# A change to a kernel

A Trainium2 kernel in raw Bass. Each change is traced through the code before it is run; then its result is given, and at the end why.

## The kernel

This version passes the check below. Parts that the changes do not touch are left out, as marked.

~~~python
from contextlib import ExitStack
import numpy as np
import concourse.bass as bass
from concourse import mybir
ALU = mybir.AluOpType
ACT = mybir.ActivationFunctionType
F32 = mybir.dt.float32
BF16 = mybir.dt.bfloat16
I32 = mybir.dt.int32
AX_X = mybir.AxisListType.X
C = 32
IMG = 64
PAD = IMG + 2
N = IMG * IMG
TAPS = 3
DD = C * TAPS * TAPS
E = DD // 2
HEADS = 8
DH = E // HEADS
SPLIT = 4
SPAN = N // SPLIT
SCALE = DH ** -0.5
P = 128
BANK = 512
ROWS = BANK // IMG
CHUNKS = N // BANK
KT = SPAN // P
TQ = 3 * C
MT = 3 * E // 4
VA = 2 * DH
PROD = 6 * DH
PROW = PROD + 3
QB = SPAN // 4
EK = E // 2
LN_EPS = 1e-5
GN_EPS = 1e-5
NEG = -1.0
LEAD = 10
# ... lines 39 to 41 left out
START = 128
FAR = START + 2 * 64
MAGIC = 1597463007.0
def constants():
# ... lines 46 to 49 left out
    quad_sum = (p[:, None] % 32 == np.arange(32)[None, :]).astype(np.float32)
    hid_sum = np.zeros((P, 8, 32), np.float32)
    for m in range(8):
        hid_sum[p, m, 4 * m + p // 32] = 1.0
    ident = np.eye(P, dtype=np.float32)
# ... lines 55 to 65 left out
class Chain:
    def __init__(self, eng, sem, base):
        self.eng, self.sem, self.base, self.n = eng, sem, base, 0
    def link(self, ins):
        self.n += 1
        ins.then_inc(self.sem, 1)
        self.eng.wait_ge(self.sem, self.base + self.n)
def preact_block(nc, LAYERS, B, x, ln_g, ln_b, wr, br, wqkv, we, conv_w, conv_b,
                 w1, b1, w2, b2, bias, k, out):
    UNITS = LAYERS * B
    UN = UNITS * HEADS
    with ExitStack() as ctx:
        def sb(name, shape, dt=F32):
            return ctx.enter_context(nc.sbuf_tensor(name, shape, dt))
        def sem(name):
            return ctx.enter_context(nc.semaphore(name))
# ... lines 82 to 94 left out
        quad_sum = sb("quad_sum_s", [P, 32])
        hid_sum = sb("hid_sum_s", [P, 256])
        ident = sb("ident_s", [P, P])
# ... lines 98 to 119 left out
        st = sb("st", [P, 8])
        var = sb("var", [P, 4])
        guess = sb("guess", [P, 2, 4])
        nw = sb("nw", [P, 2, 4])
        D = sb("D", [P, 4, P])
        rstd = sb("rstd", [P, BANK])
# ... lines 126 to 131 left out
        Q6 = sb("Q6", [PROW, 2, N], BF16)
        K6 = sb("K6", [PROW, 2, N], BF16)
        Vh = sb("Vh", [P, 2, KT, 32])
        Pt = sb("Pt", [P, 4, SPAN])
        mxs = sb("mxs", [P, 2, 2, 16])
        nm = sb("nm", [P, 16])
        cres = sb("cres", [P, 16])
        cparts = sb("cparts", [P, 2, 8, 16], BF16)
        cT = sb("cT", [48, 2, P], BF16)
        Osb = sb("Osb", [P, 2, QB])
        rden = sb("rden", [P, 8])
        rrep = sb("rrep", [P, 8, 32])
# ... lines 144 to 148 left out
        def bank(name):
            return ctx.enter_context(nc.psum_tensor(name, [P, BANK], F32))
        score = [bank("score0"), bank("score1")]
        two = ctx.enter_context(nc.psum_tensor("two", [P, 2, BANK], F32))
        wsum = bank("wsum")
        misc = bank("misc")
        aux = [bank("aux0"), bank("aux1")]
# ... lines 156 to 168 left out
        stat_ready = csem("stat_ready")
        pre_step = csem("pre_step")
        rb_ready = csem("rb_ready")
# ... lines 172 to 181 left out
        qk_in = [[csem(f"qk_in{par}_{s}") for s in range(SPLIT)] for par in range(2)]
        p1_ready = csem("p1_ready")
        max_done = csem("max_done")
        c_step = csem("c_step")
# ... lines 186 to 188 left out
        p2_ready = csem("p2_ready")
        exp_done = csem("exp_done")
        pv_done = csem("pv_done")
        vh_ready = csem("vh_ready")
        o_evac = csem("o_evac")
        den_ready = csem("den_ready")
        rec_done = csem("rec_done")
# ... lines 196 to 199 left out
        we_in = csem("we_in")
# ... lines 201 to 205 left out
        tail_act, tail_u = csem("tail_act"), csem("tail_u")
        h_ready, h_act = csem("h_ready"), csem("h_act")
        g_ready, y_done = csem("g_ready"), csem("y_done")
        z_ready, z_sb, f_ready = csem("z_ready"), csem("z_sb"), csem("f_ready")
# ... lines 210 to 218 stand in the diff
            for j in range(4):
                side = tile[32 * j:32 * j + 32, :].rearrange("p (g n) -> p g n", g=2)
                if load:
                    eng.dma_start(side, pieces[j]).then_inc(s, 16)
                else:
                    eng.dma_start(pieces[j], side).then_inc(s, 16)
        def taps(c, i):
            return T3[:, :, :].rearrange("p y x -> p (y x)")[:, bass.ds((c * ROWS + i) * IMG, BANK)]
        def steps(eng, step, between=lambda: None):
            step(0, 0, 0, True, False, first=True)
            step(1, 0, 1, True, False)
            with eng.Fori(1, LEAD // 2) as r:
                step(2 * r, r, 0, True, False)
# ... lines 232 to 244 left out
        def _(sp):
# ... lines 246 to 250 left out
            sp.dma_start(imgA[0:EK, 0:DD], ln_g.to_broadcast([EK, DD])).then_inc(consts_in, 16)
            sp.dma_start(imgA[0:EK, BANK:BANK + DD], ln_b.to_broadcast([EK, DD])).then_inc(consts_in, 16)
# ... lines 253 to 313 left out
            def load_qk(n, par, s):
                sp.wait_ge(p2_ready, START + 64 * n + 16 * s - 112)
# ... lines 316 to 322 left out
                sp.dma_start(Q6[0:3 * DH, par, tok], q[0:1].to_broadcast([3, DH, SPAN])).then_inc(qk_in[par][s], 16)
                sp.dma_start(Q6[3 * DH:5 * DH, par, tok], q[1:2].to_broadcast([2, DH, SPAN])).then_inc(qk_in[par][s], 16)
                sp.dma_start(Q6[5 * DH:6 * DH, par, tok], q[2]).then_inc(qk_in[par][s], 16)
                sp.dma_start(K6[0:3 * DH, par, tok], kk[0:3]).then_inc(qk_in[par][s], 16)
                sp.dma_start(K6[3 * DH:5 * DH, par, tok], kk[0:2]).then_inc(qk_in[par][s], 16)
                sp.dma_start(K6[5 * DH:6 * DH, par, tok], kk[0]).then_inc(qk_in[par][s], 16)
            def store_c(n, par, half):
                sp.wait_ge(ct_ready, START + 2 * n + half + 1)
                for a in range(3):
                    sp.dma_start(
                        Q6[PROD + a:PROD + a + 1, par, half * 2 * SPAN:(half + 1) * 2 * SPAN]
                        .rearrange("o (k n) -> o k n", k=16),
                        cT[16 * a:16 * a + 16, half, :]).then_inc(c_stored[half], 16)
# ... lines 336 to 355 left out
            def load_we(m):
                sp.wait_ge(fold_ready, START + m)
                sp.nop(nofuse=True)
                sp.dma_start(wes[:, :], we[m // (CHUNKS * B)]).then_inc(we_in, 16)
# ... lines 360 to 379 left out
            def step(n, r, par, pre, post, first=False, nxt=True, ahead=True):
# ... lines 381 to 387 left out
                for s in range(SPLIT):
# ... lines 389 to 392 left out
                    if post and s == 1:
                        sp.wait_ge(post_in[1 - par], START + 80 * (r - LEAD // 2 + par + 1))
# ... lines 395 to 399 left out
                    if pre and s == 2:
                        for i in range(SPLIT):
                            sp.wait_ge(qk_in[1 - par][i], START + 96 * (r + par + 1))
                        sp.nop(nofuse=True)
                        store_part(g, 0)
                    if pre and s == 3:
                        store_part(g, 1)
                        store_part(g, 2)
                if post:
                    store_new(m)
            steps(sp, step, between=lambda: load_fold(0, 0))
            store_o(UN - 1, 1, SPLIT - 1)
# ... lines 412 to 424 stand in the diff
                for dj in range(TAPS):
                    sp.dma_start(T3[C * dj:C * dj + C, :, :],
                                 t_pad[b + UNITS, :, :, dj:dj + IMG]).then_inc(tail_in, 16)
                for gh in range(2):
                    for j in range(4):
                        y = (4 * gh + j) * ROWS + 1
                        sp.dma_start(imgA[32 * j:32 * j + 32, gh * BANK:(gh + 1) * BANK]
# ... lines 432 to 435 left out
                sp.nop(nofuse=True)
# ... lines 437 to 446 left out
                with sp.Fori(0, CHUNKS) as c:
                    g = b * CHUNKS + c
                    tok = bass.ds(c * BANK, BANK)
                    sp.dma_start(imgA[0:32, 0:BANK], x1_img[b][:, tok]).then_inc(x1_in, 16)
                    sp.wait_ge(o_done, START + g + 1)
                    sp.nop(nofuse=True)
                    sp.dma_start(out[b][:, tok], imgA[0:32, BANK:2 * BANK]).then_inc(out_stored, 16)
# ... lines 454 to 456 left out
        def _(pe):
            mm = pe.matmul
# ... lines 459 to 462 left out
            for L in range(LAYERS):
                pe.wait_ge(wprep, 14 * (L + 1))
                for i in range(3):
                    pe.wait_ge(wprep_out, 4 * L + i // 2)
                    for a in range(2):
                        last = mm(two[0:TQ, i % 2, 0:3 * E], wr_v[:, a, i * TQ:(i + 1) * TQ], wq_v[:, a, :],
                                  start=(a == 0), stop=(a == 1))
                    last.then_inc(wprep_pe, 1)
                for t in range(4):
                    for a in range(2):
                        last = mm(misc[0:MT, t:t + 1], wq_v[:, a, t * MT:(t + 1) * MT], col[0:EK, 4 + a:5 + a],
                                  start=(a == 0), stop=(a == 1), skip_group_check=True)
                last.then_inc(wprep_pe, 1)
            with pe.Fori(0, B) as b:
                for i in range(2):
                    pe.wait_ge(gn_step, START + 6 * b + (1 if i == 0 else 4))
                    mm(misc[:, i:i + 1], gn_mean[:, :], col[:, i:i + 1], start=True, stop=True).then_inc(gn_pe, 1)
            def stats(g, folded):
# ... lines 481 to 483 left out
                for i in range(2):
                    for j in range(4):
                        last = mm(aux[0][:, 4 * i + j:4 * i + j + 1],
                                  vsum[:, i, 2 * j:2 * j + 2, :].rearrange("p y x -> p (y x)"), mean_w[:, :],
                                  start=True, stop=True)
                last.then_inc(stat_ready, 1)
            def spread_rstd(g):
                pe.wait_ge(pre_step, START + 14 * (g + 1))
                mm(aux[1][:, :], ones[:, :], D[:, :, :].rearrange("p j n -> p (j n)"),
                   start=True, stop=True).then_inc(rb_ready, 1)
            def qkv(g, par, t, i):
# ... lines 495 to 500 stand in the diff
                        pe.wait_ge(qn_ready, START + 4 * g + t - 1)
                last = mm(aux[t % 2][0:MT, :], wc[:, i * 3 * E + t * MT:i * 3 * E + (t + 1) * MT],
                          T3c[:, par, i:i + ROWS, :].rearrange("p y x -> p (y x)"), start=(i == 0), stop=(i == 2))
                if i == 2:
                    last.then_inc(qkv_ready, 1)
            def turn_v(g, a2):
                pe.wait_ge(act_split, START + 5 * g + 5)
                pe.wait_ge(qn_ready, START + 4 * g + 3 + a2)
                for a in range(2 * a2, 2 * a2 + 2):
                    o = (a % 2) * E
                    pe.transpose(aux[a2][:, o + VA:o + E], vrow[:, 1, a * P:(a + 1) * P], ident[0:MT, 0:MT])
# ... lines 512 to 520 stand in the diff
                lo, hi = (18 * part) // 4, (18 * (part + 1)) // 4
                for tap in range(lo, hi):
                    a, i, jj = tap // 9, tap % 9 // 3, tap % 3
                    for j in range(4):
                        y = 2 * j + 2 - i
                        last = mm(aux[0][32 * j:32 * j + 32, 0:2 * IMG], wes[:, tap * 32:(tap + 1) * 32],
# ... lines 527 to 557 stand in the diff
                pe.wait_ge(ct_ready, START + turned)
                for i in range(2):
                    last = mm(misc[:, 4 * i:4 * i + 4], Osb[:, s % 2, i * P:(i + 1) * P], den_pick[:, :],
                              start=True, stop=True)
                last.then_inc(den_ready, 1)
            def spread_den(w):
                pe.wait_ge(rec_done, START + 2 * w + 2)
                for i in range(2):
                    last = mm(misc[:, P + i * P:2 * P + i * P],
                              rrep[:, 4 * i:4 * i + 4, :].rearrange("p j k -> p (j k)"),
                              ident[:, :], start=True, stop=True)
                last.then_inc(bc_ready, 1)
            def turn_c(n, half, normed):
                pe.wait_ge(c_step, START + 5 * (2 * n + half + 1))
                pe.wait_ge(ct_ready, START + 2 * n + half)
                pe.wait_ge(on_done, START + normed)
                pe.transpose(misc[:, BANK - P // 2:BANK].bitcast(BF16),
                             cparts[:, half, :, :].rearrange("p a k -> p (a k)"), identb[:, :]).then_inc(tr_ready, 1)
            with pe.Fori(0, LEAD // 2) as r:
                for par in range(2):
# ... lines 578 to 580 left out
                    for t in range(4):
                        for i in range(3):
                            qkv(g, par, t, i)
                    turn_v(g, 0)
                    turn_v(g, 1)
# ... lines 586 to 592 stand in the diff
                g, m = n + LEAD, n - LEAD
                folded = m if post else 0
                for s in range(SPLIT):
                    if s % 2 == 0:
                        pe.wait_ge(c_stored[s // 2], START + 48 * (n + 1))
                    if nxt:
# ... lines 599 to 611 stand in the diff
                            turn_c(n + 1, 0, 4 * n + 1)
                        if i == 4 and (s or not first):
                            den(4 * n + s - 1, (s - 1) % SPLIT, 2 * n + 2 + (1 if s >= 2 and nxt else 0))
                        if i == 6 and (s or not first):
                            spread_den(4 * n + s - 1)
# ... lines 617 to 638 stand in the diff
                    for i in range(TAPS):
                        for j in range(4):
                            y = (4 * gh + j) * ROWS + i
                            last = mm(two[32 * j:32 * j + 32, gh, :], cw[:, i * 32:(i + 1) * 32],
                                      T3[:, y:y + ROWS, :], start=(i == 0), stop=(i == 2))
                last.then_inc(tail_pe, 1)
                for i in range(2):
                    pe.wait_ge(tail_step, START + 12 * b + (7 if i == 0 else 10))
                    mm(misc[:, i:i + 1], gn_mean[:, :], col[:, i:i + 1], start=True, stop=True).then_inc(tail_pe, 1)
                pe.wait_ge(tail_u, START + 176 * (b + 1))
                pe.nop(nofuse=True)
                with pe.Fori(0, CHUNKS) as c:
                    g = b * CHUNKS + c
                    pe.wait_ge(h_act, START + g)
# ... lines 653 to 679 stand in the diff
                act.wait_ge(gn_step, START + 6 * b + 5)
                act.activation(col[:, 3:4], col[:, 2:3], ACT.Sqrt).then_inc(gn_act, 1)
            def take_rstd(g):
                act.wait_ge(rb_ready, START + g + 1)
                act.wait_ge(qn_ready, START + 4 * g)
                act.activation(rstd[:, :], aux[1][:, :], ACT.Copy).then_inc(rstd_done, 1)
            def high_part(g, t):
                act.wait_ge(qn_ready, START + 4 * g + t + 1)
                act.wait_ge(part_stored[t], START + 16 * g)
                act.activation(parts[:, t, 0, :], qn[:, t, :], ACT.Identity, bias=cq[:, t:t + 1]).then_inc(act_split, 1)
            def value_rows(g, t):
                act.wait_ge(qn_ready, START + 4 * g + t + 1)
                act.wait_ge(vt_ready, START + 2 * g)
                rows = VA if t == 2 else MT
                act.activation(vrow[0:rows, t - 2, :], qn[0:rows, t, :], ACT.Identity,
                               bias=cq[0:rows, t:t + 1]).then_inc(act_split, 1)
            def take_v(g, a2):
                act.wait_ge(vt_ready, START + 2 * g + a2 + 1)
                act.activation(Vall[:, bass.ds((g % VRING) * 4 + 2 * a2, 2), :].rearrange("p k e -> p (k e)"),
                               aux[a2][:, 0:2 * E], ACT.Copy).then_inc(vt_used, 1)
            def exps(n, s, kt):
                act.wait_ge(pv_done, START + 32 * n + 8 * s + kt - 3)
                for i in range(2):
                    act.wait_ge(p2_ready, START + 64 * n + 2 * (8 * s + kt) + i + 1)
                    act.activation(Pt[:, kt % 4, i * BANK:(i + 1) * BANK], score[i][:, :],
                                   ACT.Exp, scale=SCALE).then_inc(exp_done, 1)
            def take_o(w, s):
                act.wait_ge(pv_done, START + 8 * (w + 1))
                act.wait_ge(on_done, START + w - 1)
                act.activation(Osb[:, s % 2, :], wsum[:, 0:QB], ACT.Copy).then_inc(o_evac, 1)
            with act.Fori(0, LEAD // 2) as r:
                for par in range(2):
# ... lines 712 to 714 left out
                    for t in range(4):
                        if t < 3:
                            high_part(g, t)
                        if t >= 2:
                            value_rows(g, t)
                    take_v(g, 0)
                    take_v(g, 1)
            def step(n, r, par, pre, post, first=False, nxt=True, ahead=True):
                g = n + LEAD
# ... lines 724 to 746 stand in the diff
                act.wait_ge(tail_step, START + 12 * b + 2)
                act.activation(imgC[:, :], imgC[:, :], ACT.Exp).then_inc(tail_act, 1)
                act.wait_ge(tail_step, START + 12 * b + 11)
                act.activation(col[:, 3:4], col[:, 2:3], ACT.Sqrt).then_inc(tail_act, 1)
                with act.Fori(0, CHUNKS) as c:
                    g = b * CHUNKS + c
                    act.wait_ge(h_ready, START + g + 1)
                    act.wait_ge(y_done, START + 8 * g)
                    act.activation(hrep, two[:, 0, :], ACT.Tanh, bias=b1s[:, 0:1]).then_inc(h_act, 1)
        @block.vector
        def _(dve):
            for s in counted:
                dve.sem_inc(s, FAR if s in (p1_ready, max_done) else START)
            dve.memset(Vall[:, 0:31, :], 0.0).then_inc(setup_dve, 1)
            dve.memset(K6[96:PROW, :, :], 1.0).then_inc(setup_dve, 1)
# ... lines 762 to 765 left out
            dve.memset(Vh[:, :, :, :], 0.0).then_inc(setup_dve, 1)
            dve.memset(cparts[:, :, :, :], 0.0).then_inc(setup_dve, 1)
            dve.wait_ge(setup_dve, 8)
            dve.memset(Vh[:, :, :, DH:DH + 1], 1.0).then_inc(setup_dve, 1)
            dve.wait_ge(consts_in, 16 * CONST_DMAS)
            dve.tensor_copy(identb[:, :], ident[:, :]).then_inc(setup_dve, 1)
            wr_v = imgB[0:EK, 0:2 * DD].rearrange("p (a j) -> p a j", a=2)
            gain, shift = imgA[0:EK, 0:DD], imgA[0:EK, BANK:BANK + DD]
            for L in range(LAYERS):
# ... lines 775 to 786 left out
                for i in range(3):
                    dve.wait_ge(wprep_pe, 4 * L + i + 1)
                    dve.tensor_copy(wc[:, i * 3 * E:(i + 1) * 3 * E], two[0:TQ, i % 2, 0:3 * E]).then_inc(wprep_out, 1)
                dve.wait_ge(wprep_pe, 4 * L + 4)
                dve.tensor_copy(cq[:, :], misc[0:MT, 0:4]).then_inc(wprep_out, 1)
            square = Pt[:, 3, :]
            def group_norm(ch, b, src, pe_sem, pe_base, act_sem, act_n):
                ch.link(dve.tensor_reduce(col[:, 0:1], src[:, :], AX_X, ALU.add))
                dve.wait_ge(pe_sem, START + pe_base + 1)
                ch.link(dve.tensor_scalar(imgC[:, :], src[:, :], misc[:, 0:1], None, ALU.subtract))
                ch.link(dve.tensor_tensor(square, imgC[:, :], imgC[:, :], ALU.mult))
                ch.link(dve.tensor_reduce(col[:, 1:2], square, AX_X, ALU.add))
                dve.wait_ge(pe_sem, START + pe_base + 2)
                ch.link(dve.tensor_scalar(col[:, 2:3], misc[:, 1:2], GN_EPS, None, ALU.add))
                dve.wait_ge(act_sem, START + act_n)
                dve.reciprocal(col[:, 5:6], col[:, 3:4]).then_inc(gn_rec, 1)
                dve.wait_ge(gn_rec, START + b + 1)
                ch.link(dve.tensor_scalar(imgC[:, :], imgC[:, :], col[:, 5:6], None, ALU.mult))
            with dve.Fori(0, B) as b:
                ch = Chain(dve, gn_step, START + 6 * b)
# ... lines 807 to 831 stand in the diff
                dve.wait_ge(rstd_done, START + g + 1)
                dve.wait_ge(act_split, START + 5 * (g - 1) + reads[t])
                dve.tensor_tensor(qn[:, t, :], aux[t % 2][0:MT, :], rstd[0:MT, :], ALU.mult).then_inc(qn_ready, 1)
            def residue(g, t):
                dve.wait_ge(act_split, START + 5 * g + t + 1)
                dve.wait_ge(l_done, START + 3 * (g - 1) + t + 1)
# ... lines 838 to 866 stand in the diff
                dve.tensor_tensor(On[:, s % 2, :, 1:IMG + 1],
                                  misc[:, P:3 * P].rearrange("p (y x) -> p y x", x=IMG),
                                  Osb[:, s % 2, :].rearrange("p (y x) -> p y x", x=IMG), ALU.mult).then_inc(on_done, 1)
            def add_fold(m):
# ... lines 871 to 873 left out
                dve.tensor_tensor(tnew[:, :, 1:IMG + 1], aux[0][:, 0:2 * IMG].rearrange("p (y x) -> p y x", x=IMG),
                                  tc_[:, :, :], ALU.add).then_inc(new_ready, 1)
            dve.nop(nofuse=True)
# ... lines 877 to 923 stand in the diff
                add_fold(m)
            dve.nop(nofuse=True)
            with dve.Fori(0, B) as b:
                ch = Chain(dve, tail_step, START + 12 * b)
                dve.wait_ge(tail_in, START + 240 * (b + 1))
                dve.wait_ge(tail_pe, START + 3 * b + 1)
                both = two[:, :, :].rearrange("p a n -> p (a n)")
                ch.link(dve.tensor_scalar(square, both, cb[:, 0:1], None, ALU.add))
                ch.link(dve.tensor_scalar(imgC[:, :], square, 0.0, None, ALU.min))
                ch.link(dve.tensor_scalar(square, square, 0.0, -1.0, ALU.max, ALU.add))
                ch.link(dve.tensor_tensor(imgA[:, :], imgA[:, :], imgB[:, :], ALU.add))
                dve.wait_ge(tail_act, START + 2 * b + 1)
                ch.link(dve.tensor_tensor(imgC[:, :], imgC[:, :], square, ALU.add))
                ch.link(dve.tensor_tensor(imgB[:, :], imgA[:, :], imgC[:, :], ALU.add))
                group_norm(ch, b + B, imgB, tail_pe, 3 * b + 1, tail_act, 2 * b + 2)
                dve.nop(nofuse=True)
                with dve.Fori(0, CHUNKS) as c:
                    g = b * CHUNKS + c
                    dve.wait_ge(h_act, START + g + 1)
                    for m in range(8):
# ... lines 944 to 950 stand in the diff
                                             scalar=bias_s[:, 0:1], in1=imgA[0:32, 0:BANK],
                                             op0=ALU.add, op1=ALU.add).then_inc(o_done, 1)
        @block.gpsimd
        def _(pool):
            def sums(g, par, half):
                ch = Chain(pool, sum_step, START + 5 * g)
                pool.wait_ge(t3_in[par], START + 48 * (half + 1))
                pool.wait_ge(stat_ready, START + g)
                img = T3c[:, par, :, :]
                ch.link(pool.tensor_tensor(SQc[:, :, :], img, img, ALU.mult))
                for i, t in enumerate((img, SQc[:, :, :])):
                    ch.link(pool.tensor_tensor(vtmp[:, i, :, :], t[:, 0:ROWS, :], t[:, 1:ROWS + 1, :], ALU.add))
                    ch.link(pool.tensor_tensor(vsum[:, i, :, :], vtmp[:, i, :, :], t[:, 2:ROWS + 2, :], ALU.add))
            def low_parts(g, t):
# ... lines 965 to 968 left out
                pool.tensor_tensor(parts[:, t, 2, :], resid[:, t, :], parts[:, t, 1, :], ALU.subtract).then_inc(l_done, 1)
            def values(n, s):
                pool.wait_ge(pv_done, START + 32 * n + 8 * s - 8)
# ... lines 972 to 974 left out
                pool.tensor_copy(Vh[:, s % 2, :, 0:DH],
                                 Vall[:, bass.ds(tile, KT), bass.ds((n % HEADS) * DH, DH)]).then_inc(vh_ready, 1)
            def covered(m, par, half):
                pool.wait_ge(post_in[par], START + 80 * (half + 1))
                pool.wait_ge(new_ready, START + m)
                pool.nop(nofuse=True)
                pool.tensor_tensor(tc_[:, :, :], tq[:, par, :, 1:IMG + 1],
                                   cover[:, bass.ds((m % CHUNKS) * 2 * IMG, 2 * IMG)]
                                   .rearrange("p (y x) -> p y x", x=IMG), ALU.mult).then_inc(cov_done, 1)
# ... lines 984 to 993 left out
            def step(n, r, par, pre, post, first=False, nxt=True, ahead=True):
# ... lines 995 to 1013 left out
def host_layouts(a):
# ... lines 1015 to 1027 left out
    for i in (1, 2, 3):
# ... lines 1029 to 1032 left out
        last = np.stack([f[f"L0_conv_be{i}"].reshape(C, 3, 3).transpose(1, 2, 0).reshape(9 * C),
# ... lines 1034 to 1060 left out
~~~

## The check

Each version is built for the chip and then run in the instruction-level simulator with its race detector on. The run must end, and the outputs must be finite and agree with the reference within bounds. A version can fail by a data race, a semaphore race, a deadlock, NaN or inf, wrong values, a read of memory that it has not written, or a refusal by the build. The simulator fills memory that was never written with NaN and refuses most reads of bytes that still belong to an earlier tile.

## Change 1, to the kernel above

~~~diff
--- before.py
+++ after.py
@@ -210,9 +210,9 @@
         x1_in, o_done, out_stored = csem("x1_in"), csem("o_done"), csem("out_stored")
         SETUP = 10
         def qy(m):
-            return Pt[:, m % 4, 0:BANK]
-        zsb = Pt[:, 0, BANK:2 * BANK]
-        hrep = Pt[:, 1, BANK:2 * BANK]
+            return Pt[:, m % 4, (m // 4) * BANK:(m // 4 + 1) * BANK]
+        zsb = rstd
+        hrep = D[:, :, :].rearrange("p j n -> p (j n)")
         CONST_DMAS = 16
         def quad_dma(eng, tile, ap, s, load):
             pieces = ap.rearrange("c (g j n) -> j c g n", g=2, j=4)
@@ -412,13 +412,10 @@
             with sp.Fori((UN - LEAD) // 2, UN // 2 - 1) as r:
                 for par in range(2):
                     m = 2 * r + par
-                    load_we(m)
                     load_fold(m + 1, 1 - par)
                     store_new(m)
-            load_we(UN - 2)
             load_fold(UN - 1, 1)
             store_new(UN - 2)
-            load_we(UN - 1)
             store_new(UN - 1)
             sp.wait_ge(post_stored, START + 64 * UN)
             with sp.Fori(0, B) as b:
@@ -495,6 +492,7 @@
                 if i == 0:
                     if t == 0:
                         pe.wait_ge(w_in, START + 32 * (g + 1))
+                        pe.wait_ge(pre_step, START + 14 * g + 1)
                     if t == 1:
                         pe.wait_ge(rstd_done, START + g + 1)
                     if t >= 2:
@@ -512,9 +510,9 @@
                     last = pe.transpose(aux[a2][:, o:o + VA], vrow[0:VA, 0, a * P:(a + 1) * P],
                                         ident[0:VA, 0:VA])
                 last.then_inc(vt_ready, 1)
-            def fold(m, r, par, part, turned):
+            def fold(m, r, par, part, turned, loads):
                 if part == 0:
-                    pe.wait_ge(we_in, START + 16 * (m + 1))
+                    pe.wait_ge(we_in, START + 16 * loads)
                     pe.wait_ge(post_in[par], START + 80 * (r - LEAD // 2 + 1))
                     pe.wait_ge(vt_used, START + turned)
                     pe.wait_ge(new_ready, START + m)
@@ -527,31 +525,27 @@
                                   OPc[:, par, a, y:y + 2, 2 - jj:2 - jj + IMG], start=(tap == 0), stop=(tap == 17))
                 if part == 3:
                     last.then_inc(fold_ready, 1)
-            def p1(n, par, s, q):
+            def p1(n, par, s, q, i):
                 tile = slice(s * SPAN + q * P, s * SPAN + (q + 1) * P)
-                for i in range(2):
-                    pe.wait_ge(max_done, FAR + 64 * n + 2 * (8 * s + q) + i - 1)
-                    mm(two[:, i, :], Q6[0:PROD, par, tile],
-                       K6[0:PROD, par, s * SPAN + i * BANK:s * SPAN + (i + 1) * BANK],
-                       start=True, stop=True).then_inc(p1_ready, 1)
-            def p2(n, par, s, kt):
+                pe.wait_ge(max_done, FAR + 64 * n + 2 * (8 * s + q) + i - 1)
+                mm(two[:, i, :], Q6[0:PROD, par, tile],
+                   K6[0:PROD, par, s * SPAN + i * BANK:s * SPAN + (i + 1) * BANK],
+                   start=True, stop=True).then_inc(p1_ready, 1)
+            def p2(n, par, s, kt, i):
                 tile = slice(s * SPAN + kt * P, s * SPAN + (kt + 1) * P)
-                for i in range(2):
-                    pe.wait_ge(exp_done, START + 64 * n + 2 * (8 * s + kt) + i - 1)
-                    mm(score[i][:, :], K6[:, par, tile],
-                       Q6[:, par, s * SPAN + i * BANK:s * SPAN + (i + 1) * BANK],
-                       start=True, stop=True).then_inc(p2_ready, 1)
-            def pv(n, s, kts):
-                w = 4 * n + s
-                for kt in kts:
-                    if kt == 0:
-                        pe.wait_ge(vh_ready, START + w + 1)
-                        pe.wait_ge(o_evac, START + w)
-                    pe.wait_ge(exp_done, START + 64 * n + 16 * s + 2 * kt + 2)
-                    for j in range(4):
-                        last = mm(wsum[32 * j:32 * j + 32, 0:QB], Vh[:, s % 2, kt, :],
-                                  Pt[:, kt % 4, j * QB:(j + 1) * QB], start=(kt == 0), stop=(kt == KT - 1))
-                    last.then_inc(pv_done, 1)
+                pe.wait_ge(exp_done, START + 64 * n + 2 * (8 * s + kt) + i - 1)
+                mm(score[i][:, :], K6[:, par, tile],
+                   Q6[:, par, s * SPAN + i * BANK:s * SPAN + (i + 1) * BANK],
+                   start=True, stop=True).then_inc(p2_ready, 1)
+            def pv(n, s, kt):
+                if kt == 0:
+                    pe.wait_ge(vh_ready, START + 4 * n + s + 1)
+                    pe.wait_ge(o_evac, START + 4 * n + s)
+                pe.wait_ge(exp_done, START + 64 * n + 16 * s + 2 * kt + 2)
+                for j in range(4):
+                    last = mm(wsum[32 * j:32 * j + 32, 0:QB], Vh[:, s % 2, kt, :],
+                              Pt[:, kt % 4, j * QB:(j + 1) * QB], start=(kt == 0), stop=(kt == KT - 1))
+                last.then_inc(pv_done, 1)
             def den(w, s, turned):
                 pe.wait_ge(o_evac, START + w + 1)
                 pe.wait_ge(on_done, START + w)
@@ -586,7 +580,8 @@
             for s in range(SPLIT):
                 pe.wait_ge(qk_in[0][s], START + 96)
                 for i in range(KT):
-                    p1(0, 0, s, i)
+                    for half in range(2):
+                        p1(0, 0, s, i, half)
                 if s == 1:
                     turn_c(0, 0, 0)
             def step(n, r, par, pre, post, first=False, nxt=True, ahead=True):
@@ -599,13 +594,14 @@
                         pe.wait_ge(qk_in[1 - par][s], START + 96 * (r + 1 + par))
                     for i in range(KT):
                         q = KT * s + i
-                        if nxt:
-                            p1(n + 1, 1 - par, s, i)
-                        p2(n, par, s, i)
-                        if i == 1 and (s or not first):
-                            pv(n - (0 if s else 1), (s - 1) % SPLIT, (KT - 2, KT - 1))
-                        if i % 2 and i > 1:
-                            pv(n, s, (i - 3, i - 2))
+                        for half in range(2):
+                            if nxt:
+                                p1(n + 1, 1 - par, s, i, half)
+                            p2(n, par, s, i, half)
+                            if half == 0 and i >= 2:
+                                pv(n, s, i - 2)
+                            if half == 0 and i < 2 and (s or not first):
+                                pv(n - (0 if s else 1), (s - 1) % SPLIT, KT - 2 + i)
                         if i == 3 and s == 0:
                             turn_c(n, 1, 4 * n - 1)
                         if i == 3 and s == 2 and nxt:
@@ -617,22 +613,25 @@
                         if pre:
                             if q == 2:
                                 stats(g, folded)
-                            if q == 5:
+                            if 8 <= q < 11:
+                                qkv(g, par, 0, q - 8)
+                            if q == 10:
                                 spread_rstd(g)
-                            if 8 <= q < 20:
-                                qkv(g, par, (q - 8) // 3, (q - 8) % 3)
-                            if q in (23, 25):
-                                turn_v(g, (q - 23) // 2)
+                            if 12 <= q < 21:
+                                qkv(g, par, (q - 9) // 3, (q - 9) % 3)
+                            if q in (24, 26):
+                                turn_v(g, (q - 24) // 2)
                         if post and 27 <= q < 31:
-                            fold(m, r, par, q - 27, 2 * (g + 1) if pre else 2 * UN)
+                            fold(m, r, par, q - 27, 2 * g + 1 if pre else 2 * UN, m + 1)
             steps(pe, step)
-            pv(UN - 1, SPLIT - 1, (KT - 2, KT - 1))
+            pv(UN - 1, SPLIT - 1, KT - 2)
+            pv(UN - 1, SPLIT - 1, KT - 1)
             den(4 * UN - 1, SPLIT - 1, 2 * UN)
             spread_den(4 * UN - 1)
             with pe.Fori((UN - LEAD) // 2, UN // 2) as r:
                 for par in range(2):
                     for part in range(4):
-                        fold(2 * r + par, r + LEAD // 2, par, part, 2 * UN)
+                        fold(2 * r + par, r + LEAD // 2, par, part, 2 * UN, UN - LEAD)
             with pe.Fori(0, B) as b:
                 pe.wait_ge(tail_in, START + 240 * (b + 1))
                 for gh in range(2):
@@ -653,27 +652,29 @@
                     for i in range(3):
                         last = mm(two[:, 0, :], w1s[:, i * P:(i + 1) * P], taps(c, i), start=(i == 0), stop=(i == 2))
                     last.then_inc(h_ready, 1)
-                    def reduce_y(m):
-                        pe.wait_ge(y_done, START + 8 * g + m + 1)
-                        j = m % 4
-                        return mm(wsum[32 * j:32 * j + 32, :], hid_sum[:, 32 * m:32 * m + 32], qy(m),
-                                  start=(m < 4), stop=(m >= 4))
+                    def reduce_y(hi):
+                        for m in range(4 * hi, 4 * hi + 4):
+                            pe.wait_ge(y_done, START + 8 * g + m + 1)
+                            j = m % 4
+                            last = mm(wsum[32 * j:32 * j + 32, :], hid_sum[:, 32 * m:32 * m + 32], qy(m),
+                                      start=(m < 4), stop=(m >= 4))
+                        return last
                     for m in range(8):
                         pe.wait_ge(y_done, START + 8 * g + m - 3)
                         for i in range(3):
                             last = mm(gbank[m % 4], w2s[:, i * 1024 + m * P:i * 1024 + (m + 1) * P],
                                       taps(c, i), start=(i == 0), stop=(i == 2))
                         last.then_inc(g_ready, 1)
-                        if m == 0:
+                        if m == 4:
                             pe.wait_ge(z_sb, START + g)
-                        if m >= 1:
-                            reduce_y(m - 1)
+                            reduce_y(0)
                     pe.wait_ge(o_done, START + g)
-                    reduce_y(7).then_inc(z_ready, 1)
+                    pe.nop(nofuse=True)
                     for i in range(3):
                         mm(misc[0:32, :], b2s[:, i * 32:(i + 1) * 32], taps(c, i), start=(i == 0), stop=False)
+                    reduce_y(1).then_inc(z_ready, 1)
                     pe.wait_ge(z_sb, START + g + 1)
-                    mm(misc[0:32, :], quad_sum[:, :], zsb, start=False, stop=True).then_inc(f_ready, 1)
+                    mm(misc[0:32, :], quad_sum[:, :], zsb[:, :], start=False, stop=True).then_inc(f_ready, 1)
         @block.scalar
         def _(act):
             with act.Fori(0, B) as b:
@@ -724,23 +725,18 @@
                 for s in range(SPLIT):
                     for i in range(KT):
                         q = KT * s + i
-                        exps(n, s, i)
                         if i == 2 and (s or not first):
                             take_o(4 * n + s - 1, (s - 1) % SPLIT)
+                        exps(n, s, i)
                         if pre:
-                            if q == 6:
+                            if q == 11:
                                 take_rstd(g)
-                            if q == 12:
-                                high_part(g, 0)
-                            if q == 15:
-                                high_part(g, 1)
-                            if q == 18:
-                                high_part(g, 2)
-                                value_rows(g, 2)
-                            if q == 21:
-                                value_rows(g, 3)
-                            if q in (24, 26):
-                                take_v(g, (q - 24) // 2)
+                            if q in (13, 16, 19):
+                                high_part(g, (q - 13) // 3)
+                            if q in (19, 22):
+                                value_rows(g, 2 + (q - 19) // 3)
+                            if q in (25, 27):
+                                take_v(g, (q - 25) // 2)
             steps(act, step)
             take_o(4 * UN - 1, SPLIT - 1)
             with act.Fori(0, B) as b:
@@ -807,25 +803,34 @@
                 dve.wait_ge(gn_in, START + 64 * (b + 1))
                 dve.wait_ge(gn_stored, START + 128 * b)
                 group_norm(ch, b, imgA, gn_pe, 2 * b, gn_act, b + 1)
-            def inverse_std(g):
-                ch = Chain(dve, pre_step, START + 14 * g)
-                dve.wait_ge(stat_ready, START + g + 1)
-                ch.link(dve.tensor_copy(st[:, :], aux[0][:, 0:8]))
-                ch.link(dve.tensor_tensor(nw[:, 0, :], st[:, 0:4], st[:, 0:4], ALU.mult))
-                ch.link(dve.scalar_tensor_tensor(out=var[:, :], in0=st[:, 4:8], scalar=LN_EPS, in1=nw[:, 0, :],
-                                                 op0=ALU.add, op1=ALU.subtract))
-                ch.link(dve.tensor_scalar(guess[:, 0, :].bitcast(I32), var[:, :].bitcast(I32), -0.5, MAGIC,
-                                          ALU.mult, ALU.add))
-                for it in range(3):
-                    now, then = guess[:, it % 2, :], guess[:, 1 - it % 2, :]
-                    ch.link(dve.tensor_tensor(nw[:, 0, :], now, now, ALU.mult))
-                    ch.link(dve.scalar_tensor_tensor(out=nw[:, 1, :], in0=nw[:, 0, :], scalar=-0.5, in1=var[:, :],
-                                                     op0=ALU.mult, op1=ALU.mult))
-                    ch.link(dve.scalar_tensor_tensor(out=then, in0=nw[:, 1, :], scalar=1.5, in1=now,
-                                                     op0=ALU.add, op1=ALU.mult))
-                dve.wait_ge(rb_ready, START + g)
-                ch.link(dve.tensor_tensor(D[:, :, :], ident[:, :].unsqueeze(1).to_broadcast([P, 4, P]),
-                                          guess[:, 1, :].unsqueeze(2).to_broadcast([P, 4, P]), ALU.mult))
+            def inverse_std(g, step):
+                now, then = (guess[:, (step - 4) // 3 % 2, :], guess[:, 1 - (step - 4) // 3 % 2, :])
+                if step == 0:
+                    dve.wait_ge(stat_ready, START + g + 1)
+                    op = dve.tensor_copy(st[:, :], aux[0][:, 0:8])
+                else:
+                    dve.wait_ge(pre_step, START + 14 * g + step)
+                if step == 1:
+                    op = dve.tensor_tensor(nw[:, 0, :], st[:, 0:4], st[:, 0:4], ALU.mult)
+                elif step == 2:
+                    op = dve.scalar_tensor_tensor(out=var[:, :], in0=st[:, 4:8], scalar=LN_EPS, in1=nw[:, 0, :],
+                                                  op0=ALU.add, op1=ALU.subtract)
+                elif step == 3:
+                    op = dve.tensor_scalar(guess[:, 0, :].bitcast(I32), var[:, :].bitcast(I32), -0.5, MAGIC,
+                                           ALU.mult, ALU.add)
+                elif step in (4, 7, 10):
+                    op = dve.tensor_tensor(nw[:, 0, :], now, now, ALU.mult)
+                elif step in (5, 8, 11):
+                    op = dve.scalar_tensor_tensor(out=nw[:, 1, :], in0=nw[:, 0, :], scalar=-0.5, in1=var[:, :],
+                                                  op0=ALU.mult, op1=ALU.mult)
+                elif step in (6, 9, 12):
+                    op = dve.scalar_tensor_tensor(out=then, in0=nw[:, 1, :], scalar=1.5, in1=now,
+                                                  op0=ALU.add, op1=ALU.mult)
+                elif step == 13:
+                    dve.wait_ge(rb_ready, START + g)
+                    op = dve.tensor_tensor(D[:, :, :], ident[:, :].unsqueeze(1).to_broadcast([P, 4, P]),
+                                           guess[:, 1, :].unsqueeze(2).to_broadcast([P, 4, P]), ALU.mult)
+                op.then_inc(pre_step, 1)
             reads = (1, 2, 4, 5)
             def scale(g, t):
                 dve.wait_ge(qkv_ready, START + 4 * g + t + 1)
@@ -838,29 +843,38 @@
                 dve.scalar_tensor_tensor(out=resid[:, t, :], in0=qn[:, t, :], scalar=cq[:, t:t + 1],
                                          in1=parts[:, t, 0, :], op0=ALU.add,
                                          op1=ALU.subtract).then_inc(r_ready, 1)
-            def row_max(n, s, q):
-                for i in range(2):
-                    dve.wait_ge(p1_ready, FAR + 64 * n + 2 * (8 * s + q) + i + 1)
-                    dve.tensor_reduce(mxs[:, s // 2, i, (s % 2) * 8 + q:(s % 2) * 8 + q + 1], two[:, i, :],
-                                      AX_X, ALU.max).then_inc(max_done, 1)
-            def split_c(n, half):
-                ch = Chain(dve, c_step, START + 5 * (2 * n + half))
-                dve.wait_ge(max_done, FAR + 64 * n + 32 * (half + 1))
-                ch.link(dve.tensor_tensor(nm[:, :], mxs[:, half, 0, :], mxs[:, half, 1, :], ALU.max))
-                ch.link(dve.tensor_scalar(cparts[:, half, 0, :], nm[:, :], NEG, None, ALU.mult))
-                ch.link(dve.scalar_tensor_tensor(out=cres[:, :], in0=nm[:, :], scalar=NEG,
-                                                 in1=cparts[:, half, 0, :], op0=ALU.mult, op1=ALU.subtract))
-                ch.link(dve.tensor_copy(cparts[:, half, 1, :], cres[:, :]))
-                ch.link(dve.tensor_tensor(cparts[:, half, 2, :], cres[:, :], cparts[:, half, 1, :], ALU.subtract))
+            def row_max(n, s, q, i):
+                dve.wait_ge(p1_ready, FAR + 64 * n + 2 * (8 * s + q) + i + 1)
+                dve.tensor_reduce(mxs[:, s // 2, i, (s % 2) * 8 + q:(s % 2) * 8 + q + 1], two[:, i, :],
+                                  AX_X, ALU.max).then_inc(max_done, 1)
+            def split_c(n, half, step):
+                if step == 0:
+                    dve.wait_ge(max_done, FAR + 64 * n + 32 * (half + 1))
+                    op = dve.tensor_tensor(nm[:, :], mxs[:, half, 0, :], mxs[:, half, 1, :], ALU.max)
+                else:
+                    dve.wait_ge(c_step, START + 5 * (2 * n + half) + step)
+                if step == 1:
+                    op = dve.tensor_scalar(cparts[:, half, 0, :], nm[:, :], NEG, None, ALU.mult)
+                elif step == 2:
+                    op = dve.scalar_tensor_tensor(out=cres[:, :], in0=nm[:, :], scalar=NEG,
+                                                  in1=cparts[:, half, 0, :], op0=ALU.mult, op1=ALU.subtract)
+                elif step == 3:
+                    op = dve.tensor_copy(cparts[:, half, 1, :], cres[:, :])
+                elif step == 4:
+                    op = dve.tensor_tensor(cparts[:, half, 2, :], cres[:, :], cparts[:, half, 1, :], ALU.subtract)
+                op.then_inc(c_step, 1)
             def take_c(n, half):
                 dve.wait_ge(tr_ready, START + 2 * n + half + 1)
                 dve.wait_ge(c_stored[half], START + 48 * n)
                 dve.tensor_copy(cT[:, half, :], misc[0:48, BANK - P // 2:BANK].bitcast(BF16)).then_inc(ct_ready, 1)
-            def take_den(w):
-                dve.wait_ge(den_ready, START + w + 1)
-                ch = Chain(dve, rec_done, START + 2 * w)
-                ch.link(dve.reciprocal(rden[:, :], misc[:, 0:8]))
-                ch.link(dve.tensor_copy(rrep[:, :, :], rden[:, :].unsqueeze(2).to_broadcast([P, 8, 32])))
+            def take_den(w, step):
+                if step == 0:
+                    dve.wait_ge(den_ready, START + w + 1)
+                    dve.reciprocal(rden[:, :], misc[:, 0:8]).then_inc(rec_done, 1)
+                else:
+                    dve.wait_ge(rec_done, START + 2 * w + 1)
+                    dve.tensor_copy(rrep[:, :, :],
+                                    rden[:, :].unsqueeze(2).to_broadcast([P, 8, 32])).then_inc(rec_done, 1)
             def normalise(n, s):
                 dve.wait_ge(bc_ready, START + 4 * n + s + 1)
                 dve.wait_ge(on_stored[s % 2], START + 64 * (2 * n + s // 2))
@@ -877,47 +891,52 @@
             with dve.Fori(0, LEAD // 2) as r:
                 for par in range(2):
                     g = 2 * r + par
-                    inverse_std(g)
+                    for k in range(14):
+                        inverse_std(g, k)
                     for t in range(4):
                         scale(g, t)
                     for t in range(3):
                         residue(g, t)
             for s in range(SPLIT):
                 for i in range(KT):
-                    row_max(0, s, i)
+                    for half in range(2):
+                        row_max(0, s, i, half)
                 if s == 1:
-                    split_c(0, 0)
+                    for k in range(5):
+                        split_c(0, 0, k)
                     take_c(0, 0)
             def step(n, r, par, pre, post, first=False, nxt=True, ahead=True):
                 g, m = n + LEAD, n - LEAD
                 for s in range(SPLIT):
                     for i in range(KT):
                         q = KT * s + i
-                        if nxt:
-                            row_max(n + 1, s, i)
-                        if i == 1 and s == 0:
-                            split_c(n, 1)
-                        if i == 4 and s == 0:
-                            take_c(n, 1)
-                        if i == 1 and s == 2 and nxt:
-                            split_c(n + 1, 0)
-                        if i == 4 and s == 2 and nxt:
-                            take_c(n + 1, 0)
-                        if i == 5 and (s or not first):
-                            take_den(4 * n + s - 1)
-                        if i == 7 and (s or not first):
-                            normalise(n - (0 if s else 1), (s - 1) % SPLIT)
-                        if pre:
-                            if q == 3:
-                                inverse_std(g)
-                            if q in (11, 14, 17, 20):
-                                scale(g, (q - 11) // 3)
-                            if q in (13, 16, 19):
-                                residue(g, (q - 13) // 3)
+                        for half in range(2):
+                            h = 2 * i + half
+                            if nxt:
+                                row_max(n + 1, s, i, half)
+                            if h < 5 and s == 0:
+                                split_c(n, 1, h)
+                            if h < 5 and s == 2 and nxt:
+                                split_c(n + 1, 0, h)
+                            if h == 7 and s == 0:
+                                take_c(n, 1)
+                            if h == 7 and s == 2 and nxt:
+                                take_c(n + 1, 0)
+                            if h in (10, 11) and (s or not first):
+                                take_den(4 * n + s - 1, h - 10)
+                            if h == 15 and (s or not first):
+                                normalise(n - (0 if s else 1), (s - 1) % SPLIT)
+                            if pre and 3 <= q < 10:
+                                inverse_std(g, 2 * (q - 3) + half)
+                            if pre and half and q in (12, 15, 18, 21):
+                                scale(g, (q - 12) // 3)
+                            if pre and half and q in (14, 17, 20):
+                                residue(g, (q - 14) // 3)
                 if post:
                     add_fold(m)
             steps(dve, step)
-            take_den(4 * UN - 1)
+            take_den(4 * UN - 1, 0)
+            take_den(4 * UN - 1, 1)
             normalise(UN - 1, SPLIT - 1)
             dve.nop(nofuse=True)
             with dve.Fori(UN - LEAD, UN) as m:
@@ -944,7 +963,7 @@
                         dve.wait_ge(g_ready, START + 8 * g + m + 1)
                         dve.tensor_tensor(qy(m), gbank[m % 4], hrep, ALU.mult).then_inc(y_done, 1)
                     dve.wait_ge(z_ready, START + g + 1)
-                    dve.tensor_copy(zsb, wsum[:, :]).then_inc(z_sb, 1)
+                    dve.tensor_copy(zsb[:, :], wsum[:, :]).then_inc(z_sb, 1)
                     dve.wait_ge(f_ready, START + g + 1)
                     dve.wait_ge(x1_in, START + 16 * (g + 1))
                     dve.scalar_tensor_tensor(out=imgA[0:32, BANK:2 * BANK], in0=misc[0:32, :],
~~~

### Trace

1. Hunks in order.
 - `qy`, `zsb`, `hrep` move to eight half rows of `Pt`, to `rstd` and to `D`.
 - The SP drain loses its three `load_we` calls.
 - `qkv` gains a `pre_step` wait.
 - `fold` takes `loads`, and its `vt_used` bound drops to `2 * g + 1`.
 - `p1`, `p2`, `pv` are split by half or by tile, and the PE step is interleaved anew.
 - `reduce_y` becomes two groups of four, and the bias matmuls into `misc` come before the second.
 - ACT: `take_o` precedes `exps`; its pre work shifts by a few q.
 - DVE: `inverse_std`, `split_c`, `take_den` become single steps, and their places move.

2. Tail operands. `rstd` is [P,512] F32 and `D` flattens to 512 columns, the shapes of `zsb` and `hrep`. ACT writes `D` after `h_ready`, a PE increment later than every `spread_rstd` read; the skill's TensorE page says matmuls complete in program order. DVE writes `rstd` at `z_ready`, after its own last `scale`. In chunk g+1, `hrep` is overwritten only after `y_done >= START + 8*g`, and `zsb` only after DVE has waited for `f_ready` of chunk g. Whether left-out lines alias these two buffers is not visible.

3. `qy`: m=0..3 takes columns 0:512 of slots 0..3, m=4..7 takes 512:1024. DVE writes `qy(0)` of the next chunk after `g_ready` 8(g+1)+1, behind `reduce_y(1)` on PE, and after its own `z_ready` wait. `square` in `Pt[:, 3, :]` for the next image also comes after `z_ready`.

4. Is `wsum` summed correctly? At m=4 PE waits for `z_sb` START+g, so the old sum is copied. `reduce_y(0)` starts quadrants 0..3, one `start` each, and `reduce_y(1)` adds into the same quadrants. No other start touches `wsum` between. At m=4 the wait y_done 8g+4 needs g_ready 8g+4, already issued, so there is no cycle. The `misc` group stays open while `wsum` is written, in another bank.

5. `misc` is now written before all eight y are done. Could `gbank` hold `misc`? Its definition is left out, but the old code wrote `gbank` for m=0..3 of the next chunk without waiting for `o_done`, while DVE still had to read the result in `misc`. So `misc` cannot be one of those banks. For chunk 0, `reduce_y(0)` waits for y_done 4, which DVE issues after its `group_norm` reads of `misc`.

6. Does the drain use the right `wes`? The old drain started with `load_we(UN-LEAD)`, so the steps load m=0..UN-LEAD-1, giving 16*(UN-LEAD), the new bound. The weights are `we[m // (CHUNKS * B)]`, and the last load is for m=UN-11. With B>=2, (UN-11)//(8B) is the last layer; B=1 with several layers would be wrong. B is not printed, but the lag closes this: pre runs at g=n+10, the folded chunk is m=n-10, and `t_pad[b + UNITS]` shows layer L feeding units B later, so 8B must exceed 20 when there are several layers. With one layer the index is always 0.

7. The removed `load_we(m)` also waited for fold m-1. `load_fold(m+1, 1-par)` reuses that fold's buffer. SP runs `store_new(m-1)` first; its body is left out, but storing the new rows needs `new_ready`, which `add_fold` gives after the fold.

8. `aux[0]` now takes t=0 before the rstd spread. Stats land there at q=2; DVE step 0 copies them at q=3. The wait `START + 14 * g + 1` at PE q=8 is met exactly by that copy. `spread_rstd` at q=10 writes `aux[1]`; DVE step 13 falls at q=9, half 1. ACT copies at q=11 and t=1 at PE q=12 waits for `rstd_done`. The old reader of `aux[1]`, `take_v(g-1, 1)` at ACT q=27, precedes exps whose `exp_done` PE has awaited since, and ACT is strict FIFO.

9. The q ranges: `(q-9)//3` gives t=1,2,3 over 12..20. Scale runs at 12,15,18,21, after t ends at 10,14,17,20. t=2 at q=15 needs qn_ready 4g+1 from q=12; t=3 at 18 needs 4g+2 from 15. ACT counts h0(13), h1(16), h2 and v2(19), v3(22), the same order as before. Residue at 14,17,20 follows. `turn_v` is at 24 and 26, `take_v` at 25 and 27.

10. Fold at q=27 waits 2g+1: only `aux[0]` has been evacuated. ACT may still be reading `aux[1]`; fold writes `aux[0]`, another bank, so there is no collision.

11. `inverse_std` by hand: steps 4,5,6 use now=guess0, then=guess1; 7,8,9 swap; 10,11,12 swap back; step 13 reads guess1, as before. Each step waits for all earlier ones. Step 0 of the next g writes only `st`, last read by step 2. The final increment is no longer awaited by DVE, but PE waits for 14(g+1) before reading `D`.

12. `split_c(n,1)` at h=0..4 reads `mxs[:,1]` while `row_max(n+1,0,..)` writes `mxs[:,0]`; disjoint. At s=2 the halves swap. `turn_c` at PE i=3 waits for step 4 at h=4, and `take_c` at h=7 for the transpose. PE's p1 at i=3, half 1 needs max_done 64(n+1)+16s+6, met by DVE through i=2. No cycle.

13. `take_den`: step 1 waits 2w+1. `rden` is rewritten after den_ready of w+1, which PE issues after `spread_den(w)` has waited 2w+2. `normalise` at h=15 follows PE i=6. `turn_c` at s=2 needs on_done 4n+1, normalised at s=1.

14. `pv`: at i=2 PE first issues p2(2,0), needing exp count 3, then pv(0) needs `o_evac` 4n+s. ACT's `take_o` before exps(2) needs pv 7 of the previous window, issued at PE i=1, and on_done w-1, two windows back. exps(2) needs previous kt 6 (i=0), exps(3) kt 7 (i=1). The last window gets both tiles after the loop, before `take_o`. First trip: pv(0,0,0) waits START+0.

15. Weighed up: no fault follows from printed lines. The riskiest new access is qkv t=0 overwriting the statistics in `aux[0]`, closed by `pe.wait_ge(pre_step, START + 14 * g + 1)`. Residual doubt lies in left-out aliases and in the `load_fold` waits. The forecast is a pass.

Verdict before the run: it passes the check (chance of passing: 86 in 100).

### Result

The version passed the check.

## Why change 1 passed

A near version deadlocked:

~~~text
DeadlockException: Deadlock detected!
simulate(): machine quiescent with 11 timeline(s) still parked — deadlock:
  Core 0: PE waits for ACT, ACT waits for PE.
  The program has branches, so an instruction said to be still to come may never run.
  Core 0: PE is stuck at I-4382 (EventSemaphore, just before kernel.py:546): o_evac (Sem152) is 128 and must be >= 129. ACT I-12305 (Activation, kernel.py:709) would add 1, but comes 2 instructions after I-12302, where ACT is stuck; 39 more instructions would add to it.
[cut]
~~~

From that version to this one:

~~~diff
--- before.py
+++ after.py
@@ -670,4 +670,5 @@
                             reduce_y(0)
                     pe.wait_ge(o_done, START + g)
+                    pe.nop(nofuse=True)
                     for i in range(3):
                         mm(misc[0:32, :], b2s[:, i * 32:(i + 1) * 32], taps(c, i), start=(i == 0), stop=False)
@@ -725,7 +726,7 @@
                     for i in range(KT):
                         q = KT * s + i
-                        exps(n, s, i)
                         if i == 2 and (s or not first):
                             take_o(4 * n + s - 1, (s - 1) % SPLIT)
+                        exps(n, s, i)
                         if pre:
                             if q == 11:
~~~

The pass hangs most easily on ACT's order at `i == 2`. The new PE loop issues `p2(n, par, s, 2, 0)`, then `pv(n, s, 0)`, which waits for `o_evac` at START + 4n + s, and only then `p2(n, par, s, 2, 1)`.

`exps(n, s, 2)` handles both score halves, and its second half waits for that later `p2`. If `take_o` stood behind `exps`, PE would wait for an evacuation that ACT reaches only after PE moves on.

The near version had that order. Its message shows PE with `o_evac` at 128 needing 129, so 4n + s = 1: n = 0, s = 1. ACT's missing increment comes two instructions after its stuck point. The message does not name ACT's wait; it is likely the `p2_ready` wait of the second half.

Here `take_o` precedes `exps(n, s, i)`. It needs START + 8(w + 1) on `pv_done`, completed by the previous window's tile 7, which PE issues at i = 1, and, on `on_done`, normalisation through window w - 2, where w is the window being evacuated. Neither needs the blocked `pv`. The deciding rule comes from the code's waits: a wait must not stand ahead of the work its own increment depends on. The message confirms the PE and ACT cycle. The old kernel issued both halves inside `p2` before any `pv`, which protected the old ACT order.

On a chip. No chip run of this version is shown, and a pass in the simulator leaves that open.

The trace in hindsight. The forecast was right, and step 14 decided it: it placed `take_o` before `exps(2)` and traced it to work issued at PE i = 1. It did not spell out that the second `p2` half follows `pv`, which is why the order matters.

Step 2 is false at "In chunk g+1, `hrep` is overwritten only after `y_done >= START + 8*g`". For chunk g+1 the wait is START + 8*(g+1), so all eight products of chunk g are done.

Step 5 is also unsound for two of the four banks. In the old loop `reduce_y(0)` stood at m = 1 and waited for y_done 8g+1, which DVE issues after its read of `misc` for the previous chunk. Only the writes at m = 0 and m = 1 could precede that read, so the argument does not exclude `misc` from `gbank[2]` or `gbank[3]`; the left-out definition of `gbank` would have to settle it.

Steps 2, 6 and 7 leaned on left-out lines: aliases, B and the source of later layers, and the body of `store_new`. The pass settles these only for the tested sizes in the simulator.

To carry over. When a two-half producer loop is split so that another wait falls between the halves, check that the consumer engine issues the increment for that wait before it waits for the second half.
